# A change to a kernel

A Trainium2 kernel in raw Bass. Each change is traced through the code before it is run; then its result is given, and at the end why.

## The inputs

From the reference program:

~~~python
kernel_name = 'mk_decoder_preln_d2_seqx_r4_c01aa3'
~~~

The reference program's inputs, by name, type and shape:

~~~text
x: float32 [4, 1024, 256]
ctx_1024: float32 [4, 77, 256]
L0_attn_W_in: float32 [256, 1024]
L0_attn_conv_w: float32 [512, 4]
L0_attn_conv_b: float32 [512]
L0_attn_W_xproj: float32 [512, 48]
L0_attn_W_dt: float32 [16, 512]
L0_attn_b_dt: float32 [512]
L0_attn_A_log: float32 [512, 16]
L0_attn_D: float32 [512]
L0_attn_W_out: float32 [512, 256]
L0_ffn_router_w: float32 [256, 8]
L0_ffn_router_b: float32 [8]
L0_ffn_expert_w: float32 [8, 256, 256]
L0_ffn_expert_b: float32 [8, 256]
L1_attn_wq: float32 [256, 256]
L1_attn_wk: float32 [256, 256]
L1_attn_wv: float32 [256, 256]
L1_attn_wo: float32 [256, 256]
L1_xattn_Wq: float32 [256, 256]
L1_xattn_bq: float32 [256]
L1_xattn_Wk: float32 [256, 256]
L1_xattn_bk: float32 [256]
L1_xattn_Wv: float32 [256, 256]
L1_xattn_bv: float32 [256]
L1_xattn_Wo: float32 [256, 256]
L1_xattn_bo: float32 [256]
L1_ffn_wg: float32 [8, 256]
L1_ffn_bg: float32 [8]
L1_ffn_Wgate: float32 [8, 1024, 256]
L1_ffn_Wup: float32 [8, 1024, 256]
L1_ffn_Wdown: float32 [8, 256, 1024]
~~~

## The kernel

This version passes the check below. Parts that the changes do not touch are left out, as marked.

~~~python
from contextlib import ExitStack
import concourse.bass as bass
from concourse import mybir
import numpy as np
F32 = mybir.dt.float32
F32R = mybir.dt.float32r
BF16 = mybir.dt.bfloat16
I32 = mybir.dt.int32
U32 = mybir.dt.uint32
ALU = mybir.AluOpType
ACT = mybir.ActivationFunctionType
AX = mybir.AxisListType
P = 128
NB, SEQ, D = 4, 1024, 256
TOK = NB * SEQ
NT = TOK // P
KD = D // P
CH = 512
TC = CH // P
NCH = TOK // CH
# ... lines 21 to 32 left out
def after(eng, sem, i, per, k=None):
    eng.wait_ge(sem, i * per + (per if k is None else k))
def free(eng, sem, i, per, back=2):
    if not isinstance(i, int) or i >= back:
        eng.wait_ge(sem, (i - back + 1) * per)
def n_positive(n):
    return not isinstance(n, int) or n > 0
# ... lines 40 to 43 left out
        self.ident = self.sb(ctx, "ident", [P, P])
# ... lines 45 to 51 left out
    def sb(self, ctx, name, shape, dt=F32):
        return ctx.enter_context(self.nc.sbuf_tensor(name, shape, dt))
    def ps(self, ctx, name, shape, dt=F32):
        return ctx.enter_context(self.nc.psum_tensor(name, shape, dt))
    def sem(self, ctx, name):
        self.in_use.append(self.nc.alloc_semaphore(name=name))
        return self.in_use[-1]
# ... lines 59 to 63 left out
    def __init__(self, K, ctx, tag, heads_apart=False):
        nc = K.nc
        self.K, self.nc, self.heads_apart = K, nc, heads_apart
        sb = lambda n, s, d=F32: K.sb(ctx, f"{tag}_{n}", s, d)
# ... lines 68 to 74 left out
        sem = lambda n: K.sem(ctx, f"{tag}_{n}")
# ... lines 76 to 111 left out
    def scalar(self, eng, i, p, s_used=None, per_used=None):
# ... lines 113 to 119 left out
def load_and_constants(K):
    nc, io = K.nc, K.io
    with ExitStack() as c:
        s_x, s_c = K.sem(c, "ld_x"), K.sem(c, "ld_c")
# ... lines 124 to 136 left out
        def _(eng):
            eng.wait_ge(s_c, 1)
            nc.gpsimd.affine_select(out=K.ident[:, :], in_=K.ident[:, :], compare_op=ALU.not_equal, fill=1.0,
                                    base=0, pattern=[[-1, P]], channel_multiplier=1)
            nc.gpsimd.iota(K.iota8[:, :], pattern=[[1, 8]], base=0, channel_multiplier=0,
                           allow_small_or_imprecise_dtypes=True)
# ... lines 143 to 155 left out
def mamba(K):
    nc, io, R = K.nc, K.io, K.resid
    DI = io["mb_D"].shape[0]
    ME = DI // P
# ... lines 160 to 164 left out
    PAIRS = NST // 2
# ... lines 166 to 168 left out
    LAST = NCH - 1
    assert ME == TC == 4 and CPB == 2 and NCH > 2 and TAPS <= CH
    START = [("LN0", 0), ("LN1", 0), ("XC1", 0), ("XC2", 0), ("XC0", 0), ("XC3", 0), ("LN0", 1), ("LN1", 1),
# ... lines 172 to 183 left out
    with ExitStack() as c:
        sb = lambda n, s, d=F32: K.sb(c, f"mb_{n}", s, d)
        sem = lambda n: K.sem(c, f"mb_s_{n}")
# ... lines 187 to 215 left out
        s_w, s_in, s_x1, s_x2, s_a, s_set, s_diag, s_stats, s_mv, s_veps, s_rstd, s_xn = (
# ... lines 217 to 222 left out
        s_c = [sem(f"c{j}") for j in range(PAIRS)]
        xc = lambda ch, m: xc_all[:, m if m < ME - 1 else m + ch % 2, :]
        yz = lambda ch, m: yz_all[:, (ch * ME + m) % (ME + 1), :]
        of = lambda G: (G // ITEMS, G % ITEMS // PAIRS, G % PAIRS)
        PLACE = {("LN0", 0): 6, ("LN1", 0): 0, ("XC1", 0): 1, ("XC2", 0): 2, ("XC0", 0): 3, ("XC3", 0): 4, ("LN0", 1): 5,
# ... lines 228 to 233 left out
        def bank_free(eng, name, ch):
            if (name, ch) not in START:
                eng.wait_ge(s_read, use(name, ch) - 1)
            else:
                before = [n for n in START[:START.index((name, ch))] if PLACE[n] == PLACE[name, ch]]
# ... lines 239 to 282 left out
        def step_sizes(eng, unit, ch, m):
            nth = ch * ME + m
# ... lines 285 to 295 left out
        def _(eng):
# ... lines 297 to 303 left out
            def moments(ch):
# ... lines 305 to 320 left out
            def scans(G):
# ... lines 322 to 324 left out
                if ch % 2 == 0:
                    eng.wait_ge(s_dec, 2 * G + 2)
                    both = lambda T: T[r][:, :, :].rearrange("p k t -> p (k t)")
# ... lines 328 to 424 left out
        def _(eng):
# ... lines 426 to 493 left out
            def rounded(ch, m):
                nth = ch * ME + m
# ... lines 496 to 501 left out
            def logarithm(ch, m):
                nth = ch * ME + m
# ... lines 504 to 617 left out
            def transpose(ch, k):
                if k == 0:
                    eng.wait_ge(s_xn, (ch + 1) * TC)
                bank_free(eng, f"LN{k}", ch)
                for t in range(TC):
                    last = nc.tensor.transpose(psum(f"LN{k}", ch)[:, t * P:(t + 1) * P], xn[:, t, k * P:(k + 1) * P], K.ident[:, :])
                last.then_inc(s_A, 1)
# ... lines 625 to 747 left out
        self.eng, self.sem, self.i, self.size, self.n = eng, sem, i, size, 0
# ... lines 749 to 759 left out
def _context_and_route(K, table):
    nc, io, R = K.nc, K.io, K.resid
    NE = io["t1_w"].shape[0]
    RB = 4
# ... lines 764 to 772 left out
    with ExitStack() as c:
        sb = lambda n, s, d=F32: K.sb(c, f"cr_{n}", s, d)
        sem = lambda n: K.sem(c, f"cr_{n}")
# ... lines 776 to 778 left out
        ones, before = sb("ones", [P, P]), sb("before", [P, P])
# ... lines 780 to 800 left out
        s_in, s_set, s_A, s_read, s_h, s_gelu, s_g, s_o, s_res, s_shift = (
# ... lines 802 to 807 left out
        s_out = [sem(f"out{q}") for q in range(RB)]
# ... lines 809 to 948 left out
        def _(eng):
# ... lines 950 to 964 left out
            def scatter(ch):
# ... lines 966 to 968 left out
                for t in range(TC):
                    nc.gpsimd.indirect_dma_start(K.h1_sorted, bass.IndirectOffsetOnAxis(ap=slot[q][:, t:t + 1], axis=0),
                                                 rows_[q][:, t, :], None).then_inc(s_out[q], 16)
# ... lines 972 to 978 left out
            nc.gpsimd.affine_select(out=before[:, :], in_=before[:, :], compare_op=ALU.is_ge, fill=0.0, base=-1,
                                    pattern=[[1, P]], channel_multiplier=-1).then_inc(s_set, 1)
# ... lines 981 to 988 left out
            for q in range(RB):
                eng.wait_ge(s_out[q], NCH // RB * 16 * TC)
        @block.scalar
        def _(eng):
# ... lines 993 to 997 left out
            def normalise(ch):
                q = ch % RB
                eng.wait_ge(s_shift, ch + 1)
                if ch >= RB:
                    eng.wait_ge(s_out[q], ch // RB * 16 * TC)
# ... lines 1003 to 1039 left out
        def _(eng):
# ... lines 1041 to 1086 left out
            eng.wait_ge(s_in, ALL_IN)
# ... lines 1088 to 1105 left out
def _expert_units(K, table):
    nc, io = K.nc, K.io
    NE = io["t1_w"].shape[0]
    BUFS = 4
    with ExitStack() as c:
        sb = lambda n, s, d=F32: K.sb(c, f"eu_{n}", s, d)
        sem = lambda n: K.sem(c, f"eu_{n}")
# ... lines 1113 to 1123 left out
        s_w, s_h, s_out = ([sem(f"{n}{q}") for q in range(BUFS)] for n in ("ws", "hs", "out"))
        s_in, s_set, s_mine, s_tp, s_hT, s_o, s_y, s_blank, s_meta = (
# ... lines 1126 to 1130 left out
        def _(eng):
            for i, n in enumerate(SLOTS1):
# ... lines 1133 to 1137 left out
                eng.dma_start(h[q][:, 0:n, :], K.h1_sorted[bass.ds(r, n * P), :].rearrange("(a p) d -> p a d", p=P)).then_inc(s_h[q], 16)
        @block.gpsimd
        def _(eng):
            nc.gpsimd.iota(number[:, :], pattern=[[0, 1]], base=0, channel_multiplier=1,
                           allow_small_or_imprecise_dtypes=True).then_inc(s_set, 1)
            nc.gpsimd.iota(aside[:, :, :], pattern=[[P, 2 * BUFS]], base=0, channel_multiplier=1,
                           allow_small_or_imprecise_dtypes=True).then_inc(s_set, 1)
            for i, n in enumerate(SLOTS1):
                q = i % BUFS
                eng.wait_ge(s_meta, i + 1)
                for a in range(n):
                    eng.wait_ge(s_y, upto[i] + a + 1)
                    nc.gpsimd.indirect_dma_start(K.y1_tokens, bass.IndirectOffsetOnAxis(ap=to[q][:, a:a + 1], axis=0),
                                                 y[q][:, a, :], None).then_inc(s_out[q], 16)
            for i in range(len(SLOTS1) - BUFS, len(SLOTS1)):
                eng.wait_ge(s_out[i % BUFS], written[i])
        @block.scalar
        def _(eng):
            eng.wait_ge(s_set, 3)
            eng.dma_start(b[0:NE, :], io["t1_b"]).then_inc(s_in, 16)
            for i in range(len(SLOTS1)):
# ... lines 1159 to 1162 left out
                eng.dma_start(w[q][:, :, :], io["t1_w"][bass.ds(x, 1), :, :].rearrange("a (k p) n -> p (a k) n", p=P)).then_inc(s_w[q], 16)
        @block.vector
        def _(eng):
# ... lines 1166 to 1168 left out
            def addresses(i):
                q, n = i % BUFS, SLOTS1[i]
                eng.wait_ge(s_h[q], 16 * (i // BUFS + 1))
                if i >= BUFS:
                    eng.wait_ge(s_out[q], written[i - BUFS])
# ... lines 1174 to 1192 left out
        def _(eng):
# ... lines 1194 to 1217 left out
            eng.wait_ge(s_in, 16)
# ... lines 1219 to 1223 left out
class SlotTable:
    def __init__(self, K, ctx, tag, twos, ones, ne, served=0):
        self.nc, self.twos, self.ones, self.ne, self.upto = K.nc, twos, ones, ne, twos + (ones + 1) // 2
        self.served = served
        sb = lambda n, shape: K.sb(ctx, f"{tag}_{n}", shape)
        self.region = sb("region", [P, ne])
        self.number, self.unit, self.base, self.count = sb("number", [P, 64]), sb("unit", [P, ne]), sb("base", [P, ne]), sb("count", [P, ne])
# ... lines 1231 to 1238 left out
    def numbers(self, eng):
        self.nc.gpsimd.iota(self.number[:, :], pattern=[[1, 64]], base=0, channel_multiplier=0,
                            allow_small_or_imprecise_dtypes=True).then_inc(self.s_number, 1)
# ... lines 1242 to 1249 left out
    def pairs_and_ones(self, eng):
# ... lines 1251 to 1295 left out
        for op, other in ((ALU.subtract, lambda one: one), (ALU.mult, lambda one: is_over)):
# ... lines 1297 to 1300 left out
def self_attention(K):
    with ExitStack() as c:
        q_rows, k_rows = (K.sb(c, f"sa_{n}_rows", [P, NT // 2, 2, D]) for n in ("q", "k"))
        v_dram = K.nc.dram_tensor("sa_v_dram", [TOK, D], F32).ap()
        _project_qkv(K, q_rows, k_rows, v_dram)
        _attend(K, q_rows, k_rows, v_dram)
def _project_qkv(K, q_rows, k_rows, v_dram):
    nc, io = K.nc, K.io
    with ExitStack() as c:
        ln = LayerNormFront(K, c, "qk", heads_apart=True)
        sb = lambda n, s, d=F32: K.sb(c, f"qk_{n}", s, d)
        sem = lambda n: K.sem(c, f"qk_{n}")
        w = sb("w", [P, KD, 3, D])
        v_rows = [sb(f"v_rows{p}", [P, TC, D]) for p in range(2)]
# ... lines 1315 to 1317 left out
        s_in, s_mm, s_q, s_v = (sem(n) for n in ("in", "mm", "q", "v"))
        s_out = [sem(f"out{p}") for p in range(2)]
# ... lines 1320 to 1323 left out
        def _(eng):
            def gathered(i):
                src = K.y1_tokens[0:TOK, :].rearrange("(p t) d -> p t d", p=P)[:, i * TC:(i + 1) * TC, :]
                eng.dma_start(y[i][:, :, :], src).then_inc(s_y[i], 16)
            gathered(0)
            for n, name in enumerate(("sa_wqT", "sa_wkT", "sa_wvT")):
                eng.dma_start(w[:, :, n, :], io[name].rearrange("(k p) n -> p k n", p=P)).then_inc(s_in, 16)
# ... lines 1331 to 1344 stand in the diff
                row = K.resid[:, i * TC + t, :]
                nc.vector.scalar_tensor_tensor(row, y[i][:, t, :], K.gate[:, i * TC + t:i * TC + t + 1], row, ALU.mult, ALU.add).then_inc(s_add, 1)
            eng.wait_ge(s_add, TC * (i + 1))
        def front(i, p):
            return ([("vector", lambda eng: gather(eng, i, p)), ("vector", lambda eng: ln.statistics(eng, i, p)), ("gpsimd", lambda eng: ln.gpsimd(eng, i, p))],
                    [("vector", lambda eng: ln.normalise(eng, i, p))],
                    [("tensor", lambda eng: ln.tensor(eng, i, p)), ("scalar", lambda eng: ln.scalar(eng, i, p, s_mm, TC))])
        def project(i, p, t):
            n = i * TC + t
            def rows_of(rows_):
                return rows_[:, bass.ds(i * (TC // 2) + t // 2, 1), t % 2, :].rearrange("p a d -> p (a d)")
            def pe(eng):
                if t == 0:
                    after(eng, ln.s_xnT, i, KD)
                if t >= 2 or n_positive(i):
# ... lines 1360 to 1366 left out
                                            start=(k == 0), stop=(k == KD - 1))
                last.then_inc(s_mm, 1)
            def dve(eng):
                after(eng, s_mm, i, TC, t + 1)
                nc.vector.tensor_scalar(rows_of(q_rows), pQK[t % 2][:, 0, :], 0.25, None, ALU.mult).then_inc(s_q, 1)
# ... lines 1372 to 1378 stand in the diff
        def step(i, p, more=True):
            ahead = front(i + 1, 1 - p) if more else ([], [], [])
            tile = [project(i, p, t) for t in range(TC)]
            return [ahead[0], tile[0], ahead[1], tile[1], tile[2], ahead[2], tile[3]]
# ... lines 1383 to 1396 left out
        def _(eng):
            eng.wait_ge(s_in, 48)
            emit("tensor", eng)
def _attend(K, q_rows, k_rows, v_dram):
    nc, io, R = K.nc, K.io, K.resid
    HD = 16
    C16 = D // HD
    ROWS = P // 2
    NPOS = ROWS * C16
    QB = NPOS // P
    RB = ROWS // QB
    NEG = -3e38
    HALF = NPOS // 2
    R32 = ROWS // 2
    TURN = 4
    NE = 5
    with ExitStack() as c:
        sb = lambda n, s, d=F32: K.sb(c, f"at_{n}", s, d)
# ... lines 1415 to 1426 stand in the diff
        qT = [sb(f"qT{p}", [P, 2, NPOS], F32R) for p in range(2)]
        kT = [sb(f"kT{p}", [P, 2, NPOS], F32R) for p in range(2)]
        nmrow = [sb(f"nmrow{p}", [P, NPOS], F32R) for p in range(2)]
        nmT = [sb(f"nmT{p}", [4 * QB, P], F32R) for p in range(2)]
        v = [sb(f"v{p}", [P, 2, QB, 32]) for p in range(TURN)]
        nm_of = sb("nm_of", [P, 2, 2, QB])
# ... lines 1433 to 1438 stand in the diff
        wei = sb("wei", [P, 2, C16 // 2, HD])
        weiT = sb("weiT", [P, 2, 2, ROWS])
        pF = [K.ps(c, f"at_pF{q}", [P, 512]) for q in range(2)]
        pS = [K.ps(c, f"at_pS{a}", [P, 512]) for a in range(2)]
        pE = [K.ps(c, f"at_pE{a}", [P, 512]) for a in range(2)]
        pO = [K.ps(c, f"at_pO{q}", [P, 512]) for q in range(2)]
        (s_in, s_c, s_m, s_ord, s_oT, s_half, s_hl, s_t, s_tA, s_tD, s_sc, s_max, s_nm, s_nmT, s_nmc, s_st, s_ex, s_fix, s_pv,
         s_ob, s_bk, s_tot, s_inv, s_wei, s_wT, s_wTc, s_f, s_res) = (sem(n) for n in (
# ... lines 1447 to 1453 stand in the diff
        row_of = lambda T, i: flat(T[:, bass.ds(i, 1), :])
        side = lambda a: slice(a * ROWS, (a + 1) * ROWS)
        S_PARTS = [(qb, w0, min((qb + 1) * P, w0 + 512)) for qb in range(QB) for w0 in range(0, (qb + 1) * P, 512)]
        NSP = len(S_PARTS)
        S_SIZES = [3, 3, 2, 3, 3, 3, 3, 2, 2]
        S_ORDER, extra, count = [], 1, [0, 0]
        for size in S_SIZES:
            for a in [1, 0] + [extra] * (size - 2):
                S_ORDER.append((count[a], a))
                count[a] += 1
            extra = 1 - extra if size % 2 else extra
        NS = len(S_ORDER)
        assert NS == 2 * NSP and count == [NSP, NSP]
        S_AT = [sum(S_SIZES[:n]) for n in range(len(S_SIZES) + 1)]
# ... lines 1468 to 1475 left out
        LAST = {(hf, acc_of(hf, kb)): (hf, kb) for s in SLOTS for hf, kb in s}
        FIRST = {}
        for s in SLOTS:
            for hf, kb in s:
                FIRST.setdefault((hf, acc_of(hf, kb)), (hf, kb))
        BY_ACT, BY_DVE = [0, 1, 2, 4, 5, 6], [3, 7]
        def turned(eng, pair, g):
            if g in BY_ACT:
# ... lines 1484 to 1493 stand in the diff
                eng.wait_ge(s_nmc, 2 * pair - 1)
            elif g == 1 and (not isinstance(pair, int) or pair >= 2):
                eng.wait_ge(s_res, 2 * pair - 3)
            elif g == 1 and pair == 1:
                turned(eng, 0, 7)
            for cc in range(4):
                part = qk_hl[:, lo + cc, w, :, :, :, :].rearrange("p a x y d -> p (a x y d)").bitcast(F32)
                last = nc.tensor.transpose(bank[:, cc * P:(cc + 1) * P], part, K.ident[:, :])
            last.then_inc(s_t, 1)
        def turn(eng, copy, pair, b, g, signal):
            w, lo, bank = g // 4, 4 * (g % 4), pF[g % 2]
            if g in (0, 3) and (not isinstance(pair, int) or pair >= 2):
                eng.wait_ge(s_st, 2 * NG * (2 * pair - 2))
            eng.wait_ge(s_t, 8 * pair + g + 1)
            if w == 0:
                copy(qT[b][:, :, :].rearrange("x h (b c r) -> x c (h b) r", c=C16, r=RB)[:, lo:lo + 4, :, :],
                     bank[:, :].rearrange("x (c k r) -> x c k r", c=4, r=RB)).then_inc(signal, 1)
# ... lines 1511 to 1516 stand in the diff
            diag = w1 == (qb + 1) * P
            b, h = x // 2 % 2, x % 2
            if k == 0 and h == 0:
# ... lines 1520 to 1541 stand in the diff
            if n_positive(t):
                eng.wait_ge(s_nmT, t)
            nc.vector.tensor_tensor(nm[:, :, :], nm_of[:, 0, :, :], nm_of[:, 1, :, :], ALU.min).then_inc(s_nm, 1)
            eng.wait_ge(s_nm, 3 * t + 1)
            nc.vector.tensor_copy(nm_hl[:, :, 0, :], nm[:, :, :]).then_inc(s_nm, 1)
            eng.wait_ge(s_nm, 3 * t + 2)
            nc.vector.tensor_tensor(nm_hl[:, :, 1, :], nm[:, :, :], nm_hl[:, :, 0, :].bitcast(F32), ALU.subtract).then_inc(s_nm, 1)
        def pe_max(eng, t):
# ... lines 1550 to 1554 left out
            nc.tensor.transpose(pF[0][0:4 * QB, 0:P], nm_hl[:, :, :, :].rearrange("p a x b -> p (a x b)").bitcast(F32),
                                K.ident[:, :]).then_inc(s_nmT, 1)
        def act_max(eng, t, x):
            eng.wait_ge(s_nmT, t + 1)
            nc.scalar.copy(nmT[x % 2][:, :], pF[0][0:4 * QB, 0:P]).then_inc(s_nmc, 1)
        def sp_max(eng, t, x):
# ... lines 1561 to 1563 left out
            for a in range(2):
                eng.dma_start(nmrow[x % 2][a * ROWS:a * ROWS + 2, :].bitcast(F32).rearrange("x (b q) -> x b q", q=P),
                              nmT[x % 2][a * 2 * QB:(a + 1) * 2 * QB, :].bitcast(F32)).then_inc(s_row[x % 2], 16)
        def sp_v(eng, t, x):
            if not isinstance(t, int) or t >= TURN:
                eng.wait_ge(s_pv, NG * (t - TURN + 1))
            for a in range(2):
                src = v_dram[bass.ds(t * P + a * ROWS, ROWS), :].rearrange("(kb r) (c d) -> (r c) kb d", r=RB, d=HD)
                eng.dma_start(v[x % TURN][:, a, :, 0:HD], src).then_inc(s_v[x % TURN], 16)
        def pe_exponent(eng, t, x, g, a):
# ... lines 1574 to 1576 left out
            if g or n_positive(t):
# ... lines 1578 to 1583 left out
            for n, (at, w, kb, q0) in enumerate(parts):
                nc.tensor.matmul(pE[a][:, at:at + w], kT[b][side(a), h, kb * P:(kb + 1) * P], qT[b][side(a), h, q0:q0 + w],
                                 start=(n == 0), stop=False, skip_group_check=True)
            for n, (at, w, kb, q0) in enumerate(parts):
                last = nc.tensor.matmul(pE[a][:, at:at + w], two_ones[side(a), :], nmrow[h][side(a), q0:q0 + w],
                                        start=False, stop=n == len(parts) - 1, skip_group_check=True)
            last.then_inc(s_st, 1)
        def act_exponent(eng, t, g, a):
            eng.wait_ge(s_st, t * 2 * NG + 2 * g + a + 1)
            if a == 0 and (g >= NE or n_positive(t)):
                back = g - NE if g >= NE else max(x for x in range(NG) if x % NE == g) - NG
                eng.wait_ge(s_pv, t * NG + back + 1)
            nc.scalar.activation(e[g % NE][:, a, :], pE[a][:, :], ACT.Exp).then_inc(s_ex, 1)
        def pool_keep(eng, t, g):
            eng.wait_ge(s_ex, t * 2 * NG + 2 * g + 2)
            at = 0
            for hf, kb in SLOTS[g]:
                block = e[g % NE][:, :, at:at + P].rearrange("k a (c r) -> k a c r", r=RB)
# ... lines 1602 to 1616 stand in the diff
        def pe_product(eng, t, x, use, g):
            if g == 0:
                eng.wait_ge(s_v[x % TURN], 32 * use + 32)
                if n_positive(t):
                    eng.wait_ge(s_ob, 2 * t)
# ... lines 1622 to 1625 left out
            for hf, kb in SLOTS[g]:
                w = width(hf, kb)
                for a in range(2):
                    acc = acc_of(hf, kb)
                    j = 2 * a + acc
                    first, final = FIRST[hf, acc] == (hf, kb), LAST[hf, acc] == (hf, kb)
                    last = nc.tensor.matmul(pO[hf][32 * j:32 * j + 32, HALF - w:HALF], v[x % TURN][:, a, kb, :],
                                            e[g % NE][:, a, at:at + w], start=first, stop=final, skip_group_check=True)
                    if first and w < HALF:
                        last = nc.tensor.matmul(pO[hf][32 * j:32 * j + 32, 0:HALF - w], zero_bf[:, :],
                                                ident_bf[:, 0:HALF - w], start=False, stop=True, skip_group_check=True)
                at += w
            last.then_inc(s_pv, 1)
        def left(f):
            return (o_sb[:, :, f, :].rearrange("x c (b r) -> x c b r", r=RB),
                    pO[f][:, :].rearrange("x (b c r) -> x c b r", c=C16, r=RB))
        def act_left(eng, t):
            eng.wait_ge(s_pv, NG * t + NG)
            if n_positive(t):
# ... lines 1645 to 1647 left out
        def pe_back(eng, t, half):
            for cp in range(4):
                pair = o_sb[:, half * 8 + 2 * cp:half * 8 + 2 * cp + 2, :, :].rearrange("x c f r -> x (c f r)")
                last = nc.tensor.transpose(pF[half][:, cp * P:(cp + 1) * P], pair, K.ident[:, :])
            last.then_inc(s_bk, 1)
        def dve_total(eng, t, half):
            back = pF[half][:, :].rearrange("p (k n d) -> p k d n", n=2, d=32)[:, :, 0:HD + 1, :]
            eng.wait_ge(s_bk, 2 * t + half + 1)
            nc.vector.tensor_reduce(total[:, 4 * half:4 * half + 4, :, :].rearrange("p c a d -> p (c a) d"), back,
                                    axis=AX.X, op=ALU.add).then_inc(s_tot, 1)
        def dve_divide(eng, t):
# ... lines 1659 to 1661 left out
            nc.vector.reciprocal(inv[:, :, :], total[:, :, :, HD]).then_inc(s_inv, 1)
# ... lines 1663 to 1665 left out
            nc.vector.tensor_tensor(wei[:, :, :, :].rearrange("p a c d -> p c a d"), total[:, :, :, 0:HD],
                                    inv[:, :, :].unsqueeze(3).to_broadcast([P, C16 // 2, 2, HD]), ALU.mult).then_inc(s_wei, 1)
# ... lines 1668 to 1672 left out
        def act_wei(eng, t):
# ... lines 1674 to 1676 left out
            nc.scalar.copy(weiT[:, :, :, :].rearrange("p c a r -> p a c r"),
                           pF[1][:, 0:D].rearrange("p (a c r) -> p a c r", a=2, c=2)).then_inc(s_wTc, 1)
# ... lines 1679 to 1684 left out
        def dve_add(eng, t):
            eng.wait_ge(s_f, t + 1)
            row = row_of(R, t)
            nc.vector.tensor_tensor(row, row, pF[1][:, D:2 * D], ALU.add).then_inc(s_res, 1)
        def dve_stats(eng, t):
            eng.wait_ge(s_res, t + 1)
            if t >= 2:
                eng.wait_ge(s_moments, t - 1)
            nc.vector.bn_stats(stats[:, t % 2, :], row_of(R, t)).then_inc(s_bn, 1)
        def dve_moments(eng, t):
            eng.wait_ge(s_bn, t + 1)
            nc.vector.bn_aggr(K.cross.moments[:, t, :], stats[:, t % 2, :]).then_inc(s_moments, 1)
        def tensor(eng, i, x, use, pair, before=True, nxt=True, far=True):
            turns = far and x % 2 == 0
            def group(g):
                ahead = 1 if g < 6 else 2
                on = nxt if g < 6 else far
                base = S_AT[g + 3] if g < 6 else S_AT[g - 6]
# ... lines 1703 to 1763 left out
        def scalar(eng, i, x, pair, before=True, nxt=True, far=True):
# ... lines 1765 to 1777 left out
        def vector(eng, i, x, pair, before=True, nxt=True, far=True):
            turns = far and x % 2 == 0
            def scores(g, lo, hi):
                ahead = 1 if g < 6 else 2
                if nxt if g < 6 else far:
                    base = S_AT[g + 3] if g < 6 else S_AT[g - 6]
# ... lines 1784 to 1805 left out
            if before:
# ... lines 1807 to 1809 left out
            if before:
                dve_stats(eng, i - 1)
        def gpsimd(eng, i, x, pair, splits=True):
            split = lambda lo, hi: [pool_split(eng, pair, n) for n in range(lo, hi) if splits]
# ... lines 1814 to 1829 left out
        def sync(eng, i, x, nxt=True, far=True):
            if far:
                sp_v(eng, i + 2, x + 2)
            if nxt:
                sp_max(eng, i + 1, x + 1)
        FULL = 2
        flags = lambda i: dict(nxt=i + 1 < NT, far=i + 2 < NT)
# ... lines 1837 to 1852 stand in the diff
            for i in range(FULL, NT):
                fill_rows(K, eng, K.h_sorted, i - FULL, NT - FULL, s_blanks)
                sync(eng, i, i, **flags(i))
                if 8 <= i < 8 + 3 * CrossConstants.PARTS and i % 3 == 2:
                    K.cross.load(eng, (i - 8) // 3, s_cross)
            eng.wait_ge(s_blanks, 16 * (NT - FULL))
# ... lines 1859 to 1895 stand in the diff
                dve_score(eng, 0, k)
            dve_max_parts(eng, 0)
            for k in range(HEAD):
                dve_score(eng, 1, k)
            for i in range(NT):
                vector(eng, i, i, i // 2 + 1, before=i > 0, **flags(i))
# ... lines 1902 to 1907 left out
        def _(eng):
            for g in BY_ACT:
                turn(eng, nc.scalar.copy, 0, 0, g, s_tA)
            act_max(eng, 0, 0)
            for i in range(NT):
                scalar(eng, i, i, i // 2 + 1, before=i > 0, **flags(i))
            act_left(eng, NT - 1)
# ... lines 1915 to 1931 stand in the diff
                tensor(eng, i, i, i // TURN, i // 2 + 1, before=i > 0, **flags(i))
            pe_product(eng, NT - 1, NT - 1, (NT - 1) // TURN, NG - 1)
            eng.wait_ge(s_ob, 2 * NT)
            eng.wait_ge(s_tot, 2 * NT - 2)
# ... lines 1936 to 1940 left out
class CrossConstants:
    PARTS = 5
    def __init__(self, K, ctx):
        sb = lambda n, shape: K.sb(ctx, f"xc_{n}", shape)
        NE = K.io["t2_router"].shape[1]
        self.moments = sb("moments", [P, NT, 2])
# ... lines 1947 to 1951 left out
    def load(self, eng, part, s_cross):
        io = self.io
        def start(dst, src):
            self.loads += 1
            eng.dma_start(dst, src).then_inc(s_cross, 16)
        def matrix(dst, name):
            start(dst[:, :, :], io[name].rearrange("(k p) n -> p k n", p=P))
        if part == 0:
            for k in range(KD):
                start(self.ctxT[:, k, :, :], io["ctxT"][:, k * P:(k + 1) * P, :].rearrange("b p s -> p b s"))
        elif part == 1:
            matrix(self.wk, "xa_wkT")
            matrix(self.wv, "xa_wvT")
        elif part == 2:
# ... lines 1966 to 1974 left out
def fill_rows(K, eng, sorted_, part, parts, s_fill):
    rows = sorted_.shape[0] // P
    lo, hi = part * rows // parts, (part + 1) * rows // parts
    dst = sorted_.rearrange("(p a) d -> p a d", p=P)[:, lo:hi, :]
    eng.dma_start(dst, K.blank[:, :].unsqueeze(1).to_broadcast([P, hi - lo, ROW])).then_inc(s_fill, 16)
# ... lines 1980 to 1992 left out
def _cross_attention(K, table, load_weights):
    nc, io, R = K.nc, K.io, K.resid
    HD = 16
    NH = D // HD
    HM = P // HD
    NE = io["t2_router"].shape[1]
    SCALE = float(HD) ** -0.5
    RB = 4
    DRAIN = 42
    CLOSER = 2
    def chunk_at(n, lag, first=0):
        last = NCH - 1
# ... lines 2005 to 2020 left out
    with ExitStack() as c:
        sb = lambda n, s, d=F32: K.sb(c, f"xa_{n}", s, d)
        sem = lambda n: K.sem(c, f"xa_{n}")
# ... lines 2024 to 2028 left out
        ones, before = sb("ones", [P, P]), sb("before", [P, P])
        ktwo = sb("ktwo", [P, KD, NB, 2, CTX])
        v = sb("v", [CTX, NB, HM, 2, 2 * HD])
        qT = [sb(f"qT{q}", [P, KD, CH]) for q in range(2)]
        top = sb("top", [P, NH])
        e = [sb(f"e{q}", [P, NH, CTX]) for q in range(3)]
        kT = e[2][:, 0:KD * NB, :].rearrange("p (k b) s -> p k b s", b=NB)
# ... lines 2036 to 2054 left out
        pS = K.ps(c, "xa_pS", [P, 4, 512])
        pT = [K.ps(c, f"xa_pT{q}", [P, CH]) for q in range(2)]
        pM, pO = K.ps(c, "xa_pM", [P, 512]), K.ps(c, "xa_pO", [P, 512])
        s_in, s_set, s_kT, s_kTc, s_kp, s_vp, s_vc = (sem(n) for n in ("in", "set", "kTp", "kTc", "kp", "vp", "vc"))
# ... lines 2059 to 2061 left out
        s_best, s_index, s_f, s_behind, s_e2, s_whole, s_w0, s_row, s_chosen, s_pairs, s_sofar = (
            sem(n) for n in ("best", "index", "f", "behind", "e2", "whole", "w0", "row", "chosen", "pairs", "sofar"))
        s_picked, s_slotf, s_slot, s_meta, s_table = (sem(n) for n in ("picked", "slotf", "slot", "meta", "table"))
        s_zero, s_bo, s_logit, s_home = sem("zero"), sem("bos"), sem("logits"), sem("home")
        s_out = [sem(f"out{q}") for q in range(RB)]
# ... lines 2067 to 2070 left out
        def _(eng):
            eng.dma_start(bv[:, :], io["xa_bv"].partition_broadcast(P)).then_inc(s_in, 16)
            eng.dma_start(bo[:, :], io["xa_bo"].partition_broadcast(P)).then_inc(s_in, 16)
# ... lines 2074 to 2080 left out
        def _(eng):
# ... lines 2082 to 2086 left out
            def moments(ch):
# ... lines 2088 to 2099 left out
            def largest(n):
# ... lines 2101 to 2103 left out
                nc.vector.tensor_reduce(of_group(top), scores, axis=AX.X, op=ALU.max).then_inc(s_top, 1)
            def subtract(n):
# ... lines 2106 to 2108 left out
                nc.vector.tensor_tensor(e[n % 3][:, :, :].rearrange("p (r x) s -> p r x s", r=4), scores,
                                        of_group(top).unsqueeze(3).to_broadcast([P, 4, 4, CTX]), ALU.subtract).then_inc(s_sub, 1)
            def sums(n):
# ... lines 2112 to 2114 left out
                nc.vector.tensor_reduce(total[:, :], e[n % 3][:, :, :], axis=AX.X, op=ALU.add).then_inc(s_tot, 1)
# ... lines 2116 to 2125 left out
            def normalise(ch):
                q = ch % RB
                eng.wait_ge(s_rs, ch + 1)
                if ch >= RB:
                    eng.wait_ge(s_out[q], ch // RB * 16 * TC * TOP)
                for t in range(TC):
                    nc.vector.tensor_scalar(rows_[q][:, t, 0:D], R[:, ch * TC + t, :], mv[:, t, 0:1], rstd[:, t:t + 1],
                                            ALU.subtract, ALU.mult).then_inc(s_rows, 1)
# ... lines 2134 to 2144 left out
            def numbers(ch):
                eng.wait_ge(s_index, (ch + 1) * TC)
                nc.vector.tensor_copy(index_f[:, :, :], index[:, :, 0:TOP]).then_inc(s_f, 1)
                nc.vector.tensor_tensor(behind[:, :], best[:, :, 1], best[:, :, 0], ALU.subtract).then_inc(s_behind, 1)
# ... lines 2149 to 2168 left out
            def shares(ch):
# ... lines 2170 to 2179 left out
                nc.vector.scalar_tensor_tensor(rows_[q][:, :, D + 1], e2[:, :], 1.0, rows_[q][:, :, D], ALU.subtract, ALU.mult).then_inc(s_row, 1)
# ... lines 2181 to 2185 left out
            def slots_of(ch):
                eng.wait_ge(s_picked, ch + 1)
                nc.vector.tensor_reduce(slot_f[:, :, :], picked[:, :, :, :], axis=AX.X, op=ALU.add).then_inc(s_slotf, 1)
            def whole_slots(ch):
                eng.wait_ge(s_slotf, ch + 1)
                if ch >= RB:
                    eng.wait_ge(s_out[ch % RB], ch // RB * 16 * TC * TOP)
                nc.vector.tensor_copy(slot[ch % RB][:, :, :], slot_f[:, :, :]).then_inc(s_slot, 1)
# ... lines 2194 to 2201 left out
            nc.vector.memset(before[:, :], 1.0).then_inc(s_set, 1)
            nc.vector.memset(sofar[0][:, 0, :], 0.0).then_inc(s_zero, 1)
            eng.wait_ge(s_rs0, 1)
            for t in range(TC):
                nc.vector.tensor_scalar(xn[:, t, :], R[:, t, :], moments0[:, t, 0:1], rstd0[:, t:t + 1], ALU.subtract, ALU.mult).then_inc(s_xn, 1)
            nc.vector.memset(v[:, :, :, :, :], 0.0)
            eng.wait_ge(s_set, 5)
            nc.vector.tensor_reduce(own2[:, :], own[:, :].rearrange("p (r a) -> p a r", a=2), axis=AX.X, op=ALU.add).then_inc(s_set, 1)
            eng.wait_ge(s_set, 6)
            for m in range(KD):
                eng.wait_ge(s_kTc, m + 1)
                for a in range(2):
                    nc.vector.tensor_scalar(ktwo[:, m, :, a, :], kT[:, m, :, :], own2[:, a:a + 1], None, ALU.mult).then_inc(s_kp, 1)
# ... lines 2215 to 2220 left out
            for n in range(DRAIN):
# ... lines 2222 to 2224 left out
                if n == 0:
                    eng.wait_ge(s_in, 32)
# ... lines 2227 to 2270 left out
        def _(eng):
# ... lines 2272 to 2281 left out
            def normalise(ch):
                eng.wait_ge(s_rs0, 2)
                eng.wait_ge(s_A, NTH["LN1", ch - 1] + 1)
                for t in range(TC):
                    tile = ch * TC + t
                    nc.gpsimd.tensor_scalar(xn[:, t, :], R[:, tile, :], moments0[:, tile, 0:1], rstd0[:, tile:tile + 1],
                                            ALU.subtract, ALU.mult).then_inc(s_xn, 1)
# ... lines 2289 to 2302 left out
            nc.gpsimd.affine_select(out=before[:, :], in_=before[:, :], compare_op=ALU.is_ge, fill=0.0, base=-1,
                                    pattern=[[1, P]], channel_multiplier=-1).then_inc(s_set, 1)
# ... lines 2305 to 2308 left out
            nc.gpsimd.affine_select(out=own[:, :], in_=own[:, :], compare_op=ALU.is_ge, fill=0.0, base=0,
                                    pattern=[[-HD, HM]], channel_multiplier=1).then_inc(s_set, 1)
            eng.wait_ge(s_set, 4)
            nc.gpsimd.affine_select(out=own[:, :], in_=own[:, :], compare_op=ALU.is_ge, fill=0.0, base=HD - 1,
                                    pattern=[[HD, HM]], channel_multiplier=-1).then_inc(s_set, 1)
# ... lines 2314 to 2419 left out
        def _(eng):
# ... lines 2421 to 2424 left out
            def scores(n):
# ... lines 2426 to 2430 left out
                for m in range(KD):
                    for r in range(4):
                        part = slice(32 * r, 32 * r + 32)
# ... lines 2434 to 2541 left out
def _expert_slots(K, table, weights, s_w, load_weights):
# ... lines 2543 to 2547 left out
    LAST = len(SLOTS) - 1
    with ExitStack() as c:
        sb = lambda n, s, d=F32: K.sb(c, f"et_{n}", s, d)
        sem = lambda n: K.sem(c, f"et_{n}")
# ... lines 2552 to 2568 left out
        s_out = [sem(f"out{q}") for q in range(2)]
        pC = K.ps(c, "et_pC", [P, 512])
        s_tp, s_hT, s_gu, s_silu, s_m, s_o, s_y, s_second, s_share, s_missed, s_below, s_count, s_other, s_blank, s_set, s_meta = (
# ... lines 2572 to 2594 left out
        def _(eng):
            nc.gpsimd.iota(row[:, :], pattern=[[0, 2]], base=0, channel_multiplier=1, allow_small_or_imprecise_dtypes=True)
            nc.gpsimd.iota(unpaid[:, :], pattern=[[0, 1]], base=P - 1 - TOK, channel_multiplier=-1, allow_small_or_imprecise_dtypes=True)
            nc.gpsimd.iota(down_from[:, :], pattern=[[-1, P]], base=P - 1, channel_multiplier=0,
                           allow_small_or_imprecise_dtypes=True).then_inc(s_set, 1)
# ... lines 2600 to 2663 left out
            def transpose(i):
                q, w = i % 2, SLOTS[i]
                eng.wait_ge(s_h[q], (i // 2) * 16 + 16)
                if i > 0:
                    eng.wait_ge(s_hT, i)
                for k in range(KD):
                    for a in range(w):
                        last = nc.tensor.transpose(pT[:, k, a * P:(a + 1) * P], h[q][:, a, k * P:(k + 1) * P], K.ident[:, :])
                last.then_inc(s_tp, 1)
# ... lines 2673 to 2719 left out
        K = Kernel(nc, ctx, io)
# ... lines 2721 to 2724 left out
        K.cross = CrossConstants(K, ctx)
# ... lines 2726 to 2760 left out
~~~

## The check

Each version is built for the chip and then run in the instruction-level simulator with its race detector on. The run must end, and the outputs must be finite and agree with the reference within bounds. A version can fail by a data race, a semaphore race, a deadlock, NaN or inf, wrong values, a read of memory that it has not written, or a refusal by the build. The simulator fills memory that was never written with NaN and refuses most reads of bytes that still belong to an earlier tile.

## Change 1, to the kernel above

~~~diff
--- before.py
+++ after.py
@@ -1331,14 +1331,15 @@
             def tail(i, p):
                 after(eng, s_v, i, TC)
                 for t in range(TC):
-                    of_pair = v_dram[bass.ds(i * CH + (t // 2) * 2 * P, 2 * P), :].rearrange("(h a r) d -> a h r d", h=2, a=2)
-                    eng.dma_start(of_pair[t % 2], v_rows[p][:, t, :]).then_inc(s_out[p], 16)
+                    for h in range(2):
+                        first = i * CH + (t // 2) * 2 * P + h * P + t % 2 * (P // 2)
+                        eng.dma_start(v_dram[first:first + P // 2, :], v_rows[p][h * (P // 2):(h + 1) * (P // 2), t, :]).then_inc(s_out[p], 16)
             for i in range(1, NCH):
                 gathered(i)
             for i in range(NCH):
                 tail(i, i % 2)
             for p in range(2):
-                eng.wait_ge(s_out[p], 16 * TC * (NCH // 2))
+                eng.wait_ge(s_out[p], 32 * TC * (NCH // 2))
         def gather(eng, i, p):
             eng.wait_ge(s_y[i], 16)
             for t in range(TC):
@@ -1372,7 +1373,7 @@
                 nc.vector.tensor_copy(rows_of(k_rows), pQK[t % 2][:, 1, :]).then_inc(s_q, 1)
             def act(eng):
                 if t == 0 and i >= 2:
-                    eng.wait_ge(s_out[p], (i // 2) * (16 * TC))
+                    eng.wait_ge(s_out[p], (i // 2) * (32 * TC))
                 after(eng, s_mm, i, TC, t + 1)
                 nc.scalar.copy(v_rows[p][:, t, :], pV[t % 2][:, :]).then_inc(s_v, 1)
             return [("tensor", pe), ("vector", dve), ("scalar", act)]
@@ -1415,12 +1416,10 @@
         sem = lambda n: K.sem(c, f"at_{n}")
         wo = sb("wo", [P, KD, D])
         ident_bf = sb("ident_bf", [P, P], BF16)
-        after_bf = sb("after_bf", [P, P], BF16)
         ident_half = sb("ident_half", [P, 2, P], BF16)
         after_half = sb("after_half", [P, 2, P], BF16)
         zero_bf = sb("zero_bf", [P, 32], BF16)
-        order_row = sb("order_row", [P, P])
-        order_col = sb("order_col", [P, 1])
+        order_col = sb("order_col", [P, 2])
         number_row = sb("number_row", [P, P])
         two_ones = sb("two_ones", [P, P], F32R)
         qk_hl = sb("qk_hl", [P, C16, 2, 2, 2, 2, HD], F32R)
@@ -1433,6 +1432,7 @@
         nm = sb("nm", [P, 2, QB])
         nm_hl = sb("nm_hl", [P, 2, 2, QB], F32R)
         e = [sb(f"e{g}", [P, 2, 512]) for g in range(NE)]
+        order_row = [e[0][:, 0, h * P:(h + 1) * P] for h in range(2)]
         o_sb = sb("o_sb", [P, C16, 2, R32])
         total = sb("total", [P, C16 // 2, 2, HD + 1])
         inv = sb("inv", [P, C16 // 2, 2])
@@ -1447,7 +1447,7 @@
              "in", "c", "m", "ord", "ordT", "half", "hl", "t", "tA", "tD", "sc", "max", "nms", "nmTs", "nmc", "st", "ex", "fix", "pv",
              "ob", "bk", "tot", "invs", "weis", "wT", "wTc", "f", "res"))
         s_row, s_blanks = [sem(f"row{p}") for p in range(2)], sem("blanks")
-        s_cross, s_bn, s_moments = sem("cross"), sem("bn"), sem("moments")
+        s_cross, s_bn, s_moments, s_const, s_hlk = sem("cross"), sem("bn"), sem("moments"), sem("const"), sem("hlk")
         stats = sb("stats", [P, 2, 6])
         s_v = [sem(f"v{p}s") for p in range(TURN)]
         flat = lambda a: a.rearrange("p a d -> p (a d)")
@@ -1484,10 +1484,14 @@
                 eng.wait_ge(s_tA, pair * len(BY_ACT) + BY_ACT.index(g) + 1)
             else:
                 eng.wait_ge(s_tD, pair * len(BY_DVE) + BY_DVE.index(g) + 1)
+        def splits_to(pair, n):
+            return n + 1 + (8 * pair - 4 if pair else 0)
         def pe_turn(eng, pair, g):
             w, lo, bank = g // 4, 4 * (g % 4), pF[g % 2]
-            if g % 4 == 0:
-                eng.wait_ge(s_hl, 8 * pair + 4 + g)
+            if g == 4 and pair == 0:
+                eng.wait_ge(s_hlk, 4)
+            elif g % 4 == 0:
+                eng.wait_ge(s_hl, splits_to(pair, 3 + g))
             if g >= 2:
                 turned(eng, pair, g - 2)
             elif g == 0 and n_positive(pair):
@@ -1511,6 +1515,10 @@
             else:
                 copy(kT[b][:, :, :].rearrange("x h (r c) -> x (h r) c", c=C16)[:, :, lo:lo + 4],
                      bank[:, :].rearrange("x (c k) -> x k c", c=4)).then_inc(signal, 1)
+        def score_bank(t, k):
+            a = S_ORDER[k][1]
+            nth = len([x for x in range(k) if S_ORDER[x][1] == a])
+            return (pE if t == 0 and nth % 2 else pS)[a]
         def pe_score(eng, t, x, pair, k):
             n, a = S_ORDER[k]
             qb, w0, w1 = S_PARTS[n]
@@ -1520,22 +1528,25 @@
                 turned(eng, pair, 6)
                 turned(eng, pair, 7)
             before = [x for x in range(k) if S_ORDER[x][1] == a]
-            if before:
+            if t == 0 and len(before) >= 2:
+                eng.wait_ge(s_max, before[-2] + 1)
+            elif t > 0 and before:
                 eng.wait_ge(s_max, t * NS + before[-1] + 1)
             elif n_positive(t):
                 eng.wait_ge(s_max, (t - 1) * NS + max(x for x in range(NS) if S_ORDER[x][1] == a) + 1)
-            last = nc.tensor.matmul(pS[a][:, 0:w1 - w0], qT[b][side(a), h, qb * P:(qb + 1) * P], kT[b][side(a), h, w0:w1],
+            out = score_bank(t, k)
+            last = nc.tensor.matmul(out[:, 0:w1 - w0], qT[b][side(a), h, qb * P:(qb + 1) * P], kT[b][side(a), h, w0:w1],
                                     start=True, stop=not diag)
             if diag:
                 for h in range(2):
-                    last = nc.tensor.matmul(pS[a][:, w1 - w0 - P:w1 - w0], ident_half[side(a), h, :], after_half[side(a), h, :],
+                    last = nc.tensor.matmul(out[:, w1 - w0 - P:w1 - w0], ident_half[side(a), h, :], after_half[side(a), h, :],
                                             start=False, stop=h == 1)
             last.then_inc(s_sc, 1)
         def dve_score(eng, t, k):
             n, a = S_ORDER[k]
             qb, w0, w1 = S_PARTS[n]
             eng.wait_ge(s_sc, t * NS + k + 1)
-            nc.vector.tensor_reduce(nm_of[:, w0 // 512, a, qb:qb + 1], pS[a][:, 0:w1 - w0], axis=AX.X,
+            nc.vector.tensor_reduce(nm_of[:, w0 // 512, a, qb:qb + 1], score_bank(t, k)[:, 0:w1 - w0], axis=AX.X,
                                     op=ALU.max, negate=True).then_inc(s_max, 1)
         def dve_max_parts(eng, t):
             eng.wait_ge(s_max, t * NS + NS)
@@ -1602,15 +1613,25 @@
                 nc.gpsimd.affine_select(out=block, in_=block, compare_op=ALU.is_ge, fill=0.0, base=0,
                                         pattern=[[0, 2], [1, C16], [C16, RB]], channel_multiplier=-1).then_inc(s_fix, 1)
                 at += width(hf, kb)
-        def pool_split(eng, pair, n):
+        def split_parts(pair, n):
             w, lo, a = n // 4, n // 2 % 2, n % 2
             both = (q_rows, k_rows)[w][:, bass.ds(pair, 1), a, :].rearrange("p o (c d) -> p (o c) d", d=HD
                                                                            ).unsqueeze(2).to_broadcast([P, C16, 2, HD])
             part = lambda x: (qk_hl[:, :, 0, a, :, x, :], qk_hl[:, :, 1, a, x, :, :])[w]
-            if n == 0 and n_positive(pair):
+            return both, part, lo
+        def dve_split(eng, n):
+            both, part, lo = split_parts(0, n)
+            if lo:
+                eng.wait_ge(s_hlk, n - 5)
+                nc.vector.tensor_tensor(part(1), both, part(0).bitcast(F32), ALU.subtract).then_inc(s_hlk, 1)
+            else:
+                nc.vector.tensor_copy(part(0), both).then_inc(s_hlk, 1)
+        def pool_split(eng, pair, n):
+            both, part, lo = split_parts(pair, n)
+            if n == 0 and pair > 0:
                 eng.wait_ge(s_t, 8 * pair)
             if lo:
-                eng.wait_ge(s_hl, 8 * pair + n - 1)
+                eng.wait_ge(s_hl, splits_to(pair, n - 2))
                 nc.gpsimd.tensor_tensor(part(1), both, part(0).bitcast(F32), ALU.subtract).then_inc(s_hl, 1)
             else:
                 nc.gpsimd.tensor_copy(part(0), both).then_inc(s_hl, 1)
@@ -1837,16 +1858,11 @@
         block = c.enter_context(nc.Block())
         @block.sync
         def _(eng):
+            for t in range(2):
+                sp_v(eng, t, t)
             for k, rows_ in enumerate(io["sa_woT"].rearrange("(cp k d) n -> k cp d n", k=2, d=HD)[k] for k in range(2)):
                 for cp in range(C16 // 2):
                     eng.dma_start(wo[cp * HD:(cp + 1) * HD, k, :], rows_[cp]).then_inc(s_in, 16)
-            eng.wait_ge(s_m, 3)
-            for h in range(2):
-                for a in range(2):
-                    eng.dma_start(ident_half[side(a), h, :], ident_bf[side(h), :]).then_inc(s_half, 16)
-                    eng.dma_start(after_half[side(a), h, :], after_bf[side(h), :]).then_inc(s_half, 16)
-            for t in range(2):
-                sp_v(eng, t, t)
             sp_max(eng, 0, 0)
             for i in range(FULL):
                 sync(eng, i, i)
@@ -1859,37 +1875,42 @@
             eng.wait_ge(s_cross, 16 * K.cross.loads)
         @block.gpsimd
         def _(eng):
-            nc.gpsimd.iota(order_row[:, :].rearrange("p (c r) -> p c r", r=RB), pattern=[[1, C16], [C16, RB]], base=0,
-                           channel_multiplier=0, allow_small_or_imprecise_dtypes=True).then_inc(s_ord, 1)
+            for h in range(2):
+                nc.gpsimd.iota(order_row[h].rearrange("p (a c r) -> p a c r", a=2, r=RB), pattern=[[0, 2], [1, ROWS // RB], [C16, RB]],
+                               base=h * (ROWS // RB), channel_multiplier=0, allow_small_or_imprecise_dtypes=True).then_inc(s_ord, 1)
             nc.gpsimd.iota(number_row[:, :], pattern=[[1, P]], base=0, channel_multiplier=0,
                            allow_small_or_imprecise_dtypes=True).then_inc(s_ord, 1)
-            eng.wait_ge(s_c, 1)
+            for n in range(4):
+                pool_split(eng, 0, n)
             nc.gpsimd.tensor_copy(ident_bf[:, :], K.ident[:, :]).then_inc(s_m, 1)
-            for pair in range(2):
-                for n in range(8):
-                    pool_split(eng, pair, n)
+            for p in range(TURN):
+                nc.gpsimd.memset(v[p][:, :, :, HD:HD + 1], 1.0)
+                nc.gpsimd.memset(v[p][:, :, :, HD + 1:32], 0.0)
+            for p in range(2):
+                nc.gpsimd.memset(nmrow[p][:, :].bitcast(F32), 0.0).then_inc(s_c, 1)
+            for n in range(8):
+                pool_split(eng, 1, n)
             for i in range(NT):
                 gpsimd(eng, i, i, i // 2 + 2, splits=i // 2 + 2 < NT // 2)
         @block.vector
         def _(eng):
+            for n in range(4, 8):
+                dve_split(eng, n)
+            nc.vector.memset(ident_half[:, :, :], 0.0).then_inc(s_const, 1)
+            eng.wait_ge(s_oT, 2)
+            nc.vector.tensor_copy(order_col[:, :], pF[0][:, 0:2 * P].rearrange("p (h x) -> p h x", h=2)[:, :, 0]).then_inc(s_const, 1)
+            eng.wait_ge(s_const, 2)
+            eng.wait_ge(s_ord, 3)
+            for h in range(2):
+                nc.vector.tensor_scalar(after_half[:, h, :], number_row[:, :], order_col[:, h:h + 1], NEG, ALU.is_gt, ALU.mult).then_inc(s_half, 1)
+                for a in range(2):
+                    nc.vector.tensor_copy(ident_half[side(a), h, side(h)], K.ident[side(a), side(a)]).then_inc(s_half, 1)
             nc.vector.memset(zero_bf[:, :], 0.0)
             nc.vector.memset(nm_of[:, :, :, :], -NEG)
-            nc.vector.memset(two_ones[:, :].bitcast(F32), 0.0)
-            eng.drain().then_inc(s_c, 1)
-            eng.wait_ge(s_c, 1)
+            nc.vector.memset(two_ones[:, :].bitcast(F32), 0.0).then_inc(s_const, 1)
+            eng.wait_ge(s_const, 3)
             for a in range(2):
-                nc.vector.memset(two_ones[a * ROWS:a * ROWS + 2, :].bitcast(F32), 1.0)
-            for p in range(2):
-                nc.vector.memset(nmrow[p][:, :].bitcast(F32), 0.0)
-            for p in range(TURN):
-                nc.vector.memset(v[p][:, :, :, HD:HD + 1], 1.0)
-                nc.vector.memset(v[p][:, :, :, HD + 1:32], 0.0)
-            eng.drain().then_inc(s_c, 1)
-            eng.wait_ge(s_oT, 1)
-            eng.wait_ge(s_ord, 2)
-            nc.vector.tensor_copy(order_col[:, :], pF[0][:, 0:1]).then_inc(s_m, 1)
-            eng.wait_ge(s_m, 2)
-            nc.vector.tensor_scalar(after_bf[:, :], number_row[:, :], order_col[:, 0:1], NEG, ALU.is_gt, ALU.mult).then_inc(s_m, 1)
+                nc.vector.memset(two_ones[a * ROWS:a * ROWS + 2, :].bitcast(F32), 1.0).then_inc(s_const, 1)
             turn(eng, nc.vector.tensor_copy, 0, 0, 3, s_tD)
             turn(eng, nc.vector.tensor_copy, 0, 0, 7, s_tD)
             for k in range(NS):
@@ -1915,17 +1936,20 @@
             act_wei(eng, NT - 1)
         @block.tensor
         def _(eng):
-            eng.wait_ge(s_ord, 1)
-            nc.tensor.transpose(pF[0][:, 0:P], order_row[:, :], K.ident[:, :]).then_inc(s_oT, 1)
-            eng.wait_ge(s_in, 16 * C16)
-            eng.wait_ge(s_half, 16 * 8)
-            eng.wait_ge(s_c, 2)
-            eng.wait_ge(s_m, 3)
+            for h in range(2):
+                eng.wait_ge(s_ord, h + 1)
+                nc.tensor.transpose(pF[0][:, h * P:(h + 1) * P], order_row[h], K.ident[:, :]).then_inc(s_oT, 1)
+            eng.wait_ge(s_const, 2)
             for g in range(8):
                 pe_turn(eng, 0, g)
+            eng.wait_ge(s_half, 6)
+            eng.wait_ge(s_const, 5)
             for k in range(NS):
                 pe_score(eng, 0, 0, 0, k)
             pe_max(eng, 0)
+            eng.wait_ge(s_in, 16 * C16)
+            eng.wait_ge(s_c, 2)
+            eng.wait_ge(s_m, 1)
             for k in range(HEAD):
                 pe_score(eng, 1, 1, 0, k)
             for i in range(NT):
~~~

### Trace

1. The diff, hunk by hunk.
- `tail`: each v store becomes two 64-row DMAs. `s_out[p]` now totals `32 * TC * (NCH // 2)`, and `act` waits in steps of `32 * TC`.
- Tiles: `after_bf` is gone, `order_col` is [P,2], and `order_row` becomes two views of `e[0]`.
- New semaphores: `s_const`, `s_hlk`.
- `splits_to` and the `pe_turn` waits change.
- `score_bank`: tile 0 alternates `pS[a]` and `pE[a]`.
- The split of pair 0's K half moves to the vector queue (`dve_split`).
- Sync: `sp_v` moves first, and the eight half DMAs with their `s_m` wait go.
- Pool: new iotas, plus the memsets of `v` and `nmrow`, which now raise `s_c`.
- Vector: builds the halves itself. Drains go.
- Tensor: waits move, and `s_c`, `s_m`, `s_in` now come after `pe_max(eng, 0)`.

2. V stores. The old view `(h a r) d` with r=64 gives row base + 128h + 64a + r, with a = t%2. The new `first` is i*512 + (t//2)*256 + 128h + 64(t%2), from partitions 64h to 64h+63. The rows are equal. Counts: 4 t × 2 × 16 = 128 per trip. At i=2 `act` waits for 128, at i=7 for 3*128 = 384, and the end wait is 32*4*4 = 512, which is four trips. The next trip's stores wait on `s_v`, which follows `act`'s wait, so no foreign increment can satisfy it.

3. Order values. RB=8, ROWS=64, C16=16. The old order at q = 8c+r is c+16r. For q = 64h+j it is 8h + j//8 + 16(j%8). The new iota has pattern [0,2],[1,8],[16,8] with base 8h, which gives 8h + c' + 16r at x = 64a+8c'+r. That is the old `after_bf[side(h)]` order, repeated on both sides. The transposes fill `pF[0]` columns 0..127 and 128..255, and `[:, :, 0]` picks columns 0 and 128, so `order_col` is [P,2] with the right values.

4. `ident_half`. Old row 64a+j had its one at column 64h+j. The new code zeroes it, then copies `K.ident[side(a), side(a)]` into `ident_half[side(a), h, side(h)]`: same contents. The memset is `s_const` 1, the `order_col` copy is 2, and `eng.wait_ge(s_const, 2)` precedes the copies. `s_half`: 3 per h, 6 in all, and PE waits for 6.

5. Does the alias on `e[0]` clash? Pool writes it, and PE reads it after `s_ord` h+1. The next writer is `act_exponent` for g=0, which waits on `s_st`, raised by PE matmuls after both transposes. PE matmuls complete in program order according to the Trainium skill's TensorE page, so the alias is ordered.

6. Split counts. Pool pair 0: n=0,1 raise `s_hl` to 2; n=2 waits for 1 and n=3 for 2; total 4. `splits_to(0,3)` = 4. Pair 1: g=0 waits 8, g=4 waits 12; Pool reaches 4+4 = 8 and 12. Pair 1 n=6 waits `splits_to(1,4)` = 9, its own n=4. A middle pair 4: g=0 waits 32 = 4+24+4. Vector: n=4,5 copy, n=6 waits `s_hlk` 1, n=7 waits 2, total 4, awaited at g=4. Pool's pair 1 n=0 waits `s_t` 8, after PE has read the vector's half too. `dve_split` has three free dimensions, as has the `wei` product, and only SBUF operands.

7. `score_bank`. For t=0 the same side's use k and the one two before share a bank, and the wait is `before[-2] + 1`. For t=1 the first use waits for the last `s_max` of tile 0. Can `pe_exponent` overwrite `pE` under a read? `dve_max_parts` waits for `s_max` NS before it raises `s_nm`. The `s_nm` wait inside `pe_max` is in left-out lines 1550 to 1554, though PE transposes `nm_hl` there, so some such wait is needed by the earlier version as well.

8. Vector constants. `zero_bf` and `nm_of` memsets have no increment, but `two_ones`' memset behind them raises `s_const` 3, and the vector queue is strict FIFO. `eng.wait_ge(s_const, 3)` then comes before the ones and the first `dve_score`. PE waits for 5, and 3+2 = 5. `number_row` is read after `s_ord` 3.

9. Pool's memsets: who else touches these bytes? For `v`, `sp_v` writes columns 0:HD, and the memsets write HD:32, which is disjoint. PE reads after `s_c` 2. For `nmrow`, the memset covers all partitions. `sp_max` DMAs into `nmrow[x % 2][a * ROWS:a * ROWS + 2, :]`, the same bytes, and must come after the memset.

10. What ordered that before? Vector wrote the zeros early in its own queue, drained, and only then ran `dve_max_parts`; `nm` went vector → PE `pe_max` → ACT `act_max` → SP. PE also waited `s_c` 2 first. Now the writer is Pool.

11. Trace `sp_max(eng, 0, 0)` backwards. Its source `nmT[0]` comes from `act_max`, which waits `s_nmT` 1, from `pe_max(eng, 0)`. Ahead of it PE has waited on `s_ord` 2, `s_const` 2 and 5, `s_hl` 4, `s_hlk` 4, the turn semaphores, `s_half` 6 and `s_max`. Vector has waited on `s_oT`, `s_ord` 3, `s_hlk`, `s_const`, `s_t`, `s_sc`. The latest Pool event among them is the fourth `pool_split(eng, 0, n)`, `s_hl` 4. Pool's `ident_bf` copy, the `v` memsets and `nmrow` memsets all come after it. `eng.wait_ge(s_c, 2)` stands on PE after `pe_max(eng, 0)`, and SP has no printed `s_c` wait. ACT's queue opens with turns and `act_max`, with no `s_c` either.

12. Could the left-out lines 1561 to 1563 close it? They are unchanged, and which semaphores they wait on cannot be read. Under the printed lines nothing orders Pool's memset of `nmrow[0]` against the DMA. If the memset came late, it would erase the maxima.

13. `nmrow[1]`: `sp_max(1, 1)` depends on `pe_max` of tile 1, which PE issues after its `s_c` 2 wait, so it is ordered. Only slot 0 is exposed.

14. Deadlock: Pool stops first at `s_t` 8, and PE's eight turns need only `s_hl` 4, `s_hlk` 4, ACT and vector turns. Vector needs only `s_oT` 2 and `s_ord` 3 before turn 3. No cycle appears.

15. Weighing: arithmetic, counts and banks hold. The one fault is the write after write on `nmrow[0]`, Pool's memset against the sync queue's first row DMA, since the `s_c` wait moved behind `pe_max(eng, 0)`. Time probably favours the memset, but a race detector should ask for an ordering. A data race is the forecast, with a hidden wait in `sp_max` as the main way to pass.

Verdict before the run: it fails with a data race (chance of passing: 25 in 100).

### Result

The version failed with a data race.

~~~text
RaceCondition: Single-core race (core 0)
WRITE(at_nmrow0) without proper synchronization with prior op WRITE(at_nmrow0) which is Pool instruction #556, but this WRITE is only synchronized with Pool instructions through #546. The current op is SDMA packets on HWDGE queue of SP (qSPDynamicHW) engines 0,1 (#280 on engine 0).
Prior Instruction I-11487 :  PL Memset out=[dt.float32@at_nmrow0_set:[[1024, 128], [1, 1024]]] mode=Const constant=0  update:S[at_c]++1
Current Instruction I-11212 :  SP DMACopy wait:S[at_nmc]>=1 out=[dt.float32@at_nmrow0_set:[[1024, 2], [128, 8], [1, 128]]] in=[dt.float32@at_nmT0_set:[[128, 16], [1, 1], [1, 128]]] queue=qSPDynamicHW mode=Copy oob_is_err=True cce_op=AluOpType.bypass single_packet=False ant_dge_precooked=False  update:S[at_row0]+=16
~~~

## Trying a fix

Steps 11 and 12 found it. I-11487, Pool #556, is the `at_nmrow0` memset; I-11212 waits only on `at_nmc`, which reaches Pool #546, ten instructions earlier: the fourth split, by the printed lines. Sync needs its own `s_c` wait; tensor's can stay late.

~~~diff
--- before.py
+++ after.py
@@ -1864,4 +1864,5 @@
                 for cp in range(C16 // 2):
                     eng.dma_start(wo[cp * HD:(cp + 1) * HD, k, :], rows_[cp]).then_inc(s_in, 16)
+            eng.wait_ge(s_c, 2)
             sp_max(eng, 0, 0)
             for i in range(FULL):
~~~

Only the two `nmrow` memsets raise `s_c` in the printed lines, so a count of 2 on the sync queue puts both before every row DMA. Pool reaches them without any wait on sync, so no deadlock should arise. The `v` memsets still overlap `sp_v` in time, but on disjoint columns. The remaining risk is a second fault hidden behind this one, in the shared `e[0]` bytes, the `pE` banks or a left-out line. Chance of passing: 86 in 100.

The patched version passed the check.

The pass confirms that sync's wait for `s_c` 2 orders the `nmrow[0]` memset before the row DMA, and that nothing else fails the check; the patched version was not run on a chip. It cures the fault. A count of 1 would cover slot 0, so the count of 2 gives up the overlap of the first row DMA with the `nmrow[1]` memset. PE's later `s_c` wait stays where the change put it.

## Why change 1 failed

The deciding rule, from the Trainium skill's architecture overview, is that engines synchronise only through semaphores and that unsynced access to the same memory is a real hazard. Before the change, vector zeroed `nmrow` and drained into `s_c`, and PE waited for `s_c` 2 ahead of its turns, which ordered the chain down to the DMA. On a chip a late memset would erase the negated maxima.

The trace in hindsight. The forecast was right, by the true cause. Steps 11 and 12 decided it.

Step 14 is false in its limits, though no deadlock follows. "Pool stops first at `s_t` 8": its splits n=2 and n=3 wait earlier, for `s_hl` 1 and 2. "Vector needs only `s_oT` 2 and `s_ord` 3": it also waits for `s_hlk` 1 and 2 and for `s_const` 2 and 3. PE also waits for `s_const` 2 before its turns.

Step 12's doubt is settled: no left-out line orders the DMA after the memset. Step 7 rested on a left-out wait in `pe_max`. Its "the first use waits for the last `s_max` of tile 0" is exact for side 0 alone: each side waits for its own last score, and side 1's is the one before the last, so its count is one lower. Step 15's "Time probably favours the memset" was a guess.

To carry over. When an initialising write moves to another engine, or a wait that covered it moves later, trace every later reader and writer of those bytes, DMAs included, back to the last event of the writing engine that its waits cover.
